# A change to a kernel

A Trainium2 kernel in raw Bass. Each change is traced through the code before it is run; then its result is given, and at the end why.

## The inputs

From the reference program:

~~~python
kernel_name = 'mk_sandwich_d2_jaxref_r8_17b099'
~~~

The reference program's inputs, by name, type and shape:

~~~text
L0_attn_x: float32 [16, 512, 128]
L0_attn_Wq: float32 [128, 128]
L0_attn_bq: float32 [128]
L0_attn_Wkd: float32 [128, 64]
L0_attn_bkd: float32 [64]
L0_attn_Wku: float32 [32, 256]
L0_attn_bku: float32 [256]
L0_attn_Wo: float32 [128, 128]
L0_attn_bo: float32 [128]
L0_ffn_g1: float32 [128]
L0_ffn_be1: float32 [128]
L0_ffn_mix_w: float32 [128, 128]
L0_ffn_mix_b: float32 [128]
L0_ffn_g2: float32 [128]
L0_ffn_be2: float32 [128]
L0_ffn_router_w: float32 [128, 8]
L0_ffn_w1: float32 [8, 128, 512]
L0_ffn_b1: float32 [8, 512]
L0_ffn_w2: float32 [8, 512, 128]
L0_ffn_b2: float32 [8, 128]
L1_attn_Wq: float32 [128, 128]
L1_attn_Wk: float32 [128, 128]
L1_attn_Wv: float32 [128, 128]
L1_attn_Wo: float32 [128, 128]
L1_ffn_gate_w: float32 [14, 128]
L1_ffn_w1: float32 [14, 128, 256]
L1_ffn_b1: float32 [14, 256]
L1_ffn_w2: float32 [14, 256, 128]
L1_ffn_b2: float32 [14, 128]
~~~

## The kernel

This version passes the check below. Parts that the changes do not touch are left out, as marked.

~~~python
from contextlib import ExitStack
import concourse.bass as bass
from concourse import mybir
F32 = mybir.dt.float32
BF16 = mybir.dt.bfloat16
I32 = mybir.dt.int32
U32 = mybir.dt.uint32
ALU = mybir.AluOpType
ACT = mybir.ActivationFunctionType
AX = mybir.AxisListType.X
P = 128
B, T, C = 16, 512, 128
H, D = 16, 8
TT = T // P
PAIRS = H // 2
SCALE = D ** -0.5
EPS = 1e-5
NB = 3
# ... lines 19 to 21 left out
SLOTS = TT * (H // 4)
GROUPS = 2 * SLOTS
# ... lines 24 to 29 left out
def has(b):
    return not isinstance(b, int) or 0 <= b < B
def begun(count):
    return not isinstance(count, int) or count > 0
class Attention:
    def __init__(self, stack, ctx, nc, x_sb):
        def sb(name, shape, dt=F32):
            return stack.enter_context(nc.sbuf_tensor(name, shape, dt))
        def sem(name):
            return ctx.enter_context(nc.semaphore(name))
# ... lines 40 to 43 left out
        self.probs = sb("probs", [P, 4, 2, T])
# ... lines 45 to 61 left out
        self.rstd = sb("rstd", [P, 2, TT])
# ... lines 63 to 102 left out
def attention_tensor(pe, nc, A, W, R, Q=None):
    mm, tr = nc.tensor.matmul, nc.tensor.transpose
    layer = R.layer
    first = layer * B
# ... lines 107 to 110 left out
        cur, nxt, new = turn, (turn + 1) % NB, (turn + 2) % NB
# ... lines 112 to 237 left out
        for slot in range(SLOTS):
# ... lines 239 to 297 left out
def attention_scalar(act, nc, A, W, R, Q=None):
    do = nc.scalar.activation
    layer = R.layer
    first = layer * B
# ... lines 302 to 334 left out
        for slot in range(SLOTS):
# ... lines 336 to 396 left out
def attention_vector(dve, nc, A, W, R, Q=None):
    v = nc.vector
    layer = R.layer
    first = layer * B
    schedule = max_schedule()
    def body(n, turn):
        now = n + first
        cur, nxt, new = turn, (turn + 1) % NB, (turn + 2) % NB
# ... lines 405 to 451 left out
        def add_attention():
            for t in range(TT):
                rows = A.x[:, (n - 1) * TT + t, :]
                last = v.scalar_tensor_tensor(rows, A.y[:, t, :], A.rstd[:, 1, t:t + 1], rows, ALU.mult, ALU.add)
            last.then_inc(A.x_ready, 1)
# ... lines 457 to 464 stand in the diff
            if slot == 8 and has(n - 2) and layer == 0:
# ... lines 466 to 523 left out
def attention_gpsimd(pool, nc, A, W, R, Q=None):
    g_ = nc.gpsimd
    layer = R.layer
    first = layer * B
    def body(n, turn):
        now = n + first
        cur, nxt = turn, (turn + 1) % NB
# ... lines 531 to 556 left out
        for slot in range(SLOTS):
# ... lines 558 to 587 left out
            if slot == 3 and has(n - 2) and layer == 0:
# ... lines 589 to 596 stand in the diff
def attention_sync(sp, nc, A, W, R, Q, X):
    layer = R.layer
    first = layer * B
    wide = PAIRS * T
    def body(n, turn):
        now = n + first
        cur, nxt, new = turn, (turn + 1) % NB, (turn + 2) % NB
# ... lines 604 to 629 left out
        if isinstance(n, int) and n == B + 1:
            sp.wait_ge(A.scores_full, GROUPS * (first + B))
            load_weights(sp, nc, R, X, W)
        if has(n + 3) and layer == 1:
            collect_load(sp, Q, W, n + 3)
# ... lines 635 to 641 stand in the diff
                sp.dma_start(W.kept[b].rearrange("(t p) c -> p t c", p=P), src).then_inc(R.kept_written, 16)
        if has(n + 2) and begun(LOADS * (now + 2)):
            sp.wait_ge(A.stack_loaded, LOADS * (now + 2))
            sp.sem_inc(W.passed, 1)
# ... lines 646 to 655 left out
        if has(n + 2):
            sp.wait_ge(A.parts_written, 2 * WRITES * (now + 3))
            sp.sem_inc(W.passed, 1)
            if begun(GROUPS * now):
                sp.wait_ge(A.scores_full, GROUPS * now)
                sp.sem_inc(W.passed, 1)
            if isinstance(n, int) and n == -2:
                sp.wait_ge(A.rows_set, layer + 1)
            for half in range(2):
# ... lines 665 to 672 stand in the diff
    sp.dma_start(W.stack_dram[0, ALIBI_ROW:64], W.q_rows).then_inc(A.rows_written, 16)
    sp.dma_start(W.stack_dram[1, ALIBI_ROW:64], W.k_rows[layer]).then_inc(A.rows_written, 16)
    sp.wait_ge(A.rows_written, 32 * (layer + 1))
    sp.sem_inc(W.passed, 1)
    sweep(sp, body, -2 if layer == 0 else -3)
TOP = 2
TILES = B * TT
# ... lines 680 to 689 stand in the diff
        self.norms = 2 if layer == 0 else 1
        def sb(name, shape):
            return ctx.enter_context(nc.sbuf_tensor(f"{name}{layer}", shape, F32))
        def sem(name):
            return ctx.enter_context(nc.semaphore(f"r{layer}_{name}"))
        (self.normed, self.second, self.total, self.got, self.kept, self.rows) = (bufs[name] for name in
            "normed second total got kept rows".split())
        (self.turned, self.square_sum, self.rstd, self.neg_top, self.prob) = (bufs[name] for name in
            "turned square_sum rstd neg_top prob".split())
        (self.sum, self.best, self.best_at, self.best_f, self.hot, self.chosen) = (bufs[name] for name in
# ... lines 700 to 715 stand in the diff
         self.chosen_ready) = (sem(name) for name in
            "ft_full ft_ready logits_full less_ready exp_ready chosen_ready".split())
# ... lines 718 to 726 stand in the diff
            (self.n_ready, self.gain_step, self.gain_ready, self.total_ready, self.nt_full) = (sem(name) for name in
# ... lines 728 to 734 stand in the diff
    return {name: ctx.enter_context(nc.semaphore("r_" + name)) for name in names.split()}
def routing_buffers(ctx, nc):
    def sb(name, shape, dt=F32):
        return ctx.enter_context(nc.sbuf_tensor("route_" + name, shape, dt))
    shared = sb("shared", [P, TT * (TOP + 1), C])
# ... lines 740 to 756 stand in the diff
    )
def spread(ap, axis, shape):
    return ap.unsqueeze(axis).to_broadcast(shape)
def tiles_mean_var(dve, nc, R, src, stats, mean_var, step_sem, count, var_sem):
    for t in range(TT):
        last = nc.vector.bn_stats(stats[:, t, :], src(t))
# ... lines 763 to 766 left out
        last = nc.vector.bn_aggr(mean_var[:, t, :], stats[:, t, :])
# ... lines 768 to 770 left out
        last = nc.vector.tensor_scalar(dst(t), src(t), mean_var[:, t, 0:1], rstd[:, t:t + 1],
                                       ALU.subtract, ALU.mult)
    return last
class RouteVector:
    CHOICE_STEPS = (8, 11)
    def __init__(self, dve, nc, R, A, W):
        self.dve, self.nc, self.R, self.A, self.W = dve, nc, R, A, W
    def x_norm(self, b, turn):
        dve, nc, R, A = self.dve, self.nc, self.R, self.A
# ... lines 780 to 783 left out
# ... lines 784 to 790 stand in the diff
    def mixed(self, b):
        dve, nc, R, W = self.dve, self.nc, self.R, self.W
# ... lines 793 to 802 left out
    def logits(self, b):
        dve, nc, R, W = self.dve, self.nc, self.R, self.W
        E = R.n
        step = self.CHOICE_STEPS[R.layer] * b
# ... lines 807 to 813 left out
        dve, nc, R = self.dve, self.nc, self.R
        v, E = nc.vector, R.n
        step = self.CHOICE_STEPS[R.layer] * b + 1
# ... lines 817 to 843 left out
        weight = R.weight[:, bass.ds(b * TT, TT), :]
# ... lines 845 to 854 left out
    def take_ranks(self, b):
        dve, nc, R, W = self.dve, self.nc, self.R, self.W
        v, E = nc.vector, R.n
        ranks = W.misc[:, 0:TT * E].rearrange("p (t e) -> p t e", t=TT)
        dve.wait_ge(R.ranks_full, b + 1)
        v.tensor_tensor(R.rank[:, :, 0:E], ranks, spread(W.regions[:, 0:E], 1, [P, TT, E]),
                        ALU.add).then_inc(R.ranks_taken, 1)
# ... lines 862 to 868 stand in the diff
        dve.wait_ge(R.place_step, step + 1)
        v.tensor_reduce(R.row_f[:, :, :], R.hot_rank[:, :, :, 0:E], AX.X, ALU.add).then_inc(R.place_step, 1)
# ... lines 871 to 881 stand in the diff
    count = R.norms * b + k + 1
    rstd = R.rstd[:, 2 * k, :]
    pool.wait_ge(R.var, count)
    pool.sem_inc(W.passed, 1)
# ... lines 886 to 894 left out
def route_gpsimd_gain(pool, nc, R, W, b):
    g_ = nc.gpsimd
    rstd, gain, total = R.rstd[:, 0, :], R.rstd[:, 1, :], R.square_sum[:, 0, :]
# ... lines 898 to 908 left out
    g_.tensor_tensor(gain, gain, W.minus_half[:, 0:TT], ALU.pow).then_inc(R.gain_ready, 1)
def route_gpsimd_shift(pool, nc, R, W, b):
# ... lines 911 to 913 left out
    nc.gpsimd.tensor_tensor(R.second[:, :, :], R.normed[:, :, :], spread(W.be1[:, :], 1, [P, TT, C]),
# ... lines 915 to 921 stand in the diff
    for t in range(TT):
        last = nc.tensor.transpose(W.misc[:, t * P:(t + 1) * P], R.normed[:, t, :], W.ident[:, :])
# ... lines 924 to 928 left out
        rows = slice(t * P, (t + 1) * P)
        last = nc.tensor.matmul(W.misc[:, rows], R.turned[:, rows], W.mix[:, :], start=True, stop=True)
    last.then_inc(R.mix_full, 1)
    return R.sum_ready, b + 1
# ... lines 933 to 939 stand in the diff
    E = R.n
# ... lines 941 to 945 left out
        last = nc.tensor.matmul(W.misc[:, t * E:(t + 1) * E], R.turned[:, t * P:(t + 1) * P],
                                W.router[R.layer][:, :], start=R.layer == 1, stop=True, skip_group_check=True)
# ... lines 948 to 950 left out
    mm, E = nc.tensor.matmul, R.n
# ... lines 952 to 968 left out
        last = nc.scalar.activation(R.turned[:, t * P:(t + 1) * P], src(t), ACT.Square, bias=bias(t),
                                    accum_out=R.square_sum[:, k, t:t + 1])
# ... lines 971 to 987 left out
def scatter(pool, nc, R, W, b, turn, k):
    t, j = divmod(k, TOP)
    if k == 0:
        pool.wait_ge(R.row_ready, b + 1)
        pool.sem_inc(W.passed, 1)
        pool.wait_ge(R.rows_ready, b + 1)
# ... lines 994 to 1012 stand in the diff
    got, kept = R.got[buf], R.kept[buf]
# ... lines 1014 to 1020 stand in the diff
            last = v.scalar_tensor_tensor(kept[:, t, :], got[:, t, j, :], R.weight[:, b * TT + t, j:j + 1],
                                          kept[:, t, :], ALU.mult, ALU.add)
        last.then_inc(R.got_step, 1)
        dve.wait_ge(R.got_step, step + 1 + j)
# ... lines 1025 to 1031 left out
def collect_add(dve, nc, R, A, b, buf=0):
    step = (COLLECT_STEPS + R.layer) * b + 3 + R.layer
    kept = lambda t: R.kept[buf][:, t, :]
# ... lines 1035 to 1037 left out
    rows = A.x[:, bass.ds(b * TT, TT), :]
    nc.vector.tensor_tensor(rows, rows, R.kept[buf][:, :, :], ALU.add).then_inc(R.x_collected, 1)
def collect_rstd(pool, nc, R, W, b):
    pool.wait_ge(R.got_var, b + 1)
    pool.sem_inc(W.passed, 1)
    nc.gpsimd.tensor_scalar(R.got_rstd[:, :], R.got_mean_var[:, :, 1], EPS, None, ALU.add).then_inc(R.got_eps, 1)
    pool.wait_ge(R.got_eps, b + 1)
    nc.gpsimd.tensor_tensor(R.got_rstd[:, :], R.got_rstd[:, :], W.minus_half[:, 0:TT],
                            ALU.pow).then_inc(R.got_rstd_ready, 1)
def collect_load(sp, R, W, b, buf=0, bufs=1):
    if begun(b + 1 - bufs):
# ... lines 1049 to 1054 stand in the diff
        def sb(name, shape, dt=F32):
            return stack.enter_context(nc.sbuf_tensor(f"x{R.layer}_{name}", shape, dt))
# ... lines 1057 to 1070 stand in the diff
        self.before = before
def tile_events(ctx, nc):
    def sem(name):
        return ctx.enter_context(nc.semaphore("x_" + name))
# ... lines 1075 to 1091 stand in the diff
    return not isinstance(s, int) or 0 <= s < R.slots
def expert_of(eng, R, s):
    return eng.value_load(R.table[0:1, 0, bass.ds(s, 1)], min_val=0, max_val=R.n - 1)
# ... lines 1095 to 1100 stand in the diff
            i = (k + 2) % 2
# ... lines 1102 to 1112 stand in the diff
                last = mm(W.s_ps[:, i, f * P:(f + 1) * P], X.tile_w1[:, i, f * P:(f + 1) * P],
                          X.rows_t[:, i, :], start=True, stop=True)
# ... lines 1115 to 1165 stand in the diff
            i = (k + 2) % 2
            dve.wait_ge(X.turned_full, c + 3)
# ... lines 1168 to 1199 stand in the diff
        c = s + X.before
        if is_slot(R, s + AHEAD):
            row = sp.value_load(R.table[0:1, 1, bass.ds(s + AHEAD, 1)], min_val=0,
                                max_val=R.n * REGION + (R.n - 1) * P)
# ... lines 1204 to 1210 stand in the diff
    mm = nc.tensor.matmul
    E, S = R.n, R.slots
    pe.wait_ge(R.seen_ready, B + 1)
# ... lines 1214 to 1219 left out
    mm(W.misc[0:1, 320:320 + S], R.tiles[0:E, 1:2], R.marks[0:E, 0:S], start=True, stop=True).then_inc(R.table_full, 1)
def table_vector(dve, nc, R, W):
    v = nc.vector
    E, S = R.n, R.slots
    step = R.table_start
    dve.wait_ge(R.counts_full, R.layer + 1)
# ... lines 1226 to 1281 stand in the diff
def load_weights(sp, nc, R, X, W):
    w1, b1, w2_dram, b2 = W.experts[R.layer]
    w2, bias1, bias2 = X.tail[:, :, 0:R.chunks * C], X.tail[:, :, R.chunks * C:R.chunks * (C + 1)], X.tail[:, :, R.chunks * (C + 1):]
    sp.dma_start(X.w1[:, :, :], w1.rearrange("e p f -> p e f")).then_inc(X.weights_loaded, 16)
# ... lines 1286 to 1307 left out
    shift = W.be1
# ... lines 1309 to 1320 left out
        last = v.tensor_reduce(W.row_means[:, k:k + 1], tile[:, :], AX.X, ALU.add)
# ... lines 1322 to 1326 left out
        last = v.tensor_scalar(tile[:, :], tile[:, :], W.row_means[:, k:k + 1], None, ALU.subtract)
# ... lines 1328 to 1335 left out
def fold_experts_vector(dve, nc, R, X, W):
    dve.wait_ge(W.experts_full, 1)
    bias = X.tail[:, :, R.chunks * C:R.chunks * (C + 1)]
    nc.vector.tensor_tensor(bias, bias, W.s_ps[:, 0, 0:R.n * R.chunks].rearrange("p (e f) -> p e f", f=R.chunks),
# ... lines 1340 to 1345 stand in the diff
            return ctx.enter_context(nc.semaphore(name))
# ... lines 1347 to 1349 left out
        def sb(stack, name, shape, dt=F32):
            return stack.enter_context(nc.sbuf_tensor(name + "_sb", shape, dt))
        def constant(name, ap, rows=None):
            if rows is not None:
                ap = ap.partition_broadcast(rows)
            tile = sb(ctx, name, list(ap.shape), ap.dtype)
            loads.append((tile, ap))
            return tile
# ... lines 1358 to 1365 stand in the diff
        (W.wkd, W.wku, W.wk1, W.wv1, W.bq, W.bk) = (constant(name, weights[name]) for name in
            "wkd wku wk1 wv1 bq bk".split())
        (W.bkd, W.mix) = (constant(name, weights[name]) for name in
            "bkd mix".split())
        (W.bo, W.be1, W.mix_b) = (constant(name, weights[name], P) for name in
            "bo be1 mix_b".split())
        W.columns, W.row_means, W.router_bias = sb(ctx, "columns", [P, 5]), sb(ctx, "row_means", [P, 5]), sb(ctx, "router_bias", [1, 8])
        for k, name in enumerate("bv be1 g1 g2 be2".split()):
            loads.append((W.columns[:, k:k + 1], weights[name].unsqueeze(1)))
        W.q_rows, W.k_rows = consts["q_rows"], consts["k_rows"]
        W.experts = weights["experts"]
        def dram(name, shape, dt=F32):
            return nc.dram_tensor(name, shape, dt, kind="Internal").ap()
# ... lines 1379 to 1392 stand in the diff
        all_loaded = (constants_loaded, 16 * len(loads))
        bufs = routing_buffers(ctx, nc)
        bufs["passed"] = W.passed
        bufs.update(table_events(ctx, nc))
        tiles = tile_events(ctx, nc)
        R = []
        for layer in range(2):
            experts, _, width = weights["experts"][layer][0].shape
            R.append(Routing(ctx, nc, bufs, layer, experts, width, R[0].table_steps if layer == 1 else 0,
                             R[0].weights_loads if layer == 1 else 0))
        with ExitStack() as stack:
            A = Attention(stack, ctx, nc, x_sb)
        X = []
        for layer in range(2):
            with ExitStack() as stack:
                X.append(Experts(stack, nc, R[layer], tiles, R[0].slots if layer == 1 else 0))
# ... lines 1409 to 1420 left out
        W.wait_for_x = wait_for_x
# ... lines 1422 to 1425 left out
        def _(sp):
            for b in range(2):
                sp.dma_start(x_sb[:, b * TT:(b + 1) * TT, :], x_view[:, b * TT:(b + 1) * TT, :]).then_inc(x_first, 16)
            for tile, ap in loads[0::2]:
# ... lines 1430 to 1435 stand in the diff
                experts_sync(sp, nc, R[layer], X[layer], W)
                experts_done(sp, R[layer], X[layer])
            def body(b, k, i):
                if has(b + 1):
                    collect_load(sp, R[1], W, b + 1, (k + 1) % 2, 2)
                if has(b - 1):
                    sp.wait_ge(R[1].x_collected, b)
# ... lines 1443 to 1449 stand in the diff
        def _(pe):
# ... lines 1451 to 1468 left out
                experts_scalar(act, nc, R[layer], X[layer], W)
# ... lines 1470 to 1475 stand in the diff
            for layer in range(2):
# ... lines 1477 to 1479 left out
                table_vector(dve, nc, R[layer], W)
# ... lines 1481 to 1498 stand in the diff
        def _(pool):
# ... lines 1500 to 1519 stand in the diff
    lead = a.shape[:-1]
# ... lines 1521 to 1526 left out
    at = np.arange(P)
# ... lines 1528 to 1533 left out
    for half in range(2):
        bias = slopes[half::2][:, None] * np.arange(T)[None, :] / SCALE
# ... lines 1536 to 1539 left out
    slots = TOP * TILES + MAX_E
    return dict(
        ident=np.eye(P, dtype=f), ident16=np.eye(P).astype(bf16),
        causal=np.where(at[None, :] > at[:, None], NEG, 0.0).astype(bf16),
        before=(at[:, None] < at[None, :]).astype(bf16), ones16=np.ones((P, P)).astype(bf16),
        ones32=np.ones((P, 2), f), zeros=np.zeros((P, C), f),
        upto=(np.arange(MAX_E)[:, None] <= np.arange(MAX_E)[None, :]).astype(f),
        partition=at[:, None].astype(f), numbers=np.tile(np.arange(slots, dtype=f), (P, 1)),
        regions=np.tile(np.arange(MAX_E, dtype=f) * REGION, (P, 1)), minus_half=np.full((P, 8), -0.5, f),
# ... lines 1549 to 1585 left out
~~~

## The check

Each version is built for the chip and then run in the instruction-level simulator with its race detector on. The run must end, and the outputs must be finite and agree with the reference within bounds. A version can fail by a data race, a semaphore race, a deadlock, NaN or inf, wrong values, a read of memory that it has not written, or a refusal by the build. The simulator fills memory that was never written with NaN and refuses most reads of bytes that still belong to an earlier tile. The race detector takes semaphore waits and drains, with what follows from them, as order. Queue order serves between TensorE's matmuls and transposes, except in the row-tile case below; on another engine it does not order a compute instruction's write after an earlier compute instruction's read, whatever the distance. It also counts as data races, when nothing orders them, two engines on one PSUM bank and 32-partition quadrant, reads included; two matmuls from different row tiles of one tiling mode into one bank and quadrant; and two Pool instructions in which different Q7 cores both read or both write the same 16 partitions, the cores being counted from each operand's start partition. A wait on an engine's compute instruction covers its earlier compute instructions. Most reads of SBUF or PSUM bytes last written under another tensor's name are refused, padding included.

## Change 1, to the kernel above

~~~diff
--- before.py
+++ after.py
@@ -457,8 +457,6 @@
         def x_in(t):
             return A.x[:, (n + 2) * TT + t, :]
         for slot in range(SLOTS):
-            if slot == 0 and has(n + 3) and layer == 1:
-                collect_index(dve, nc, Q, n + 3, turn)
             groups = schedule[slot] if has(n + 1) else []
             for ph, g in groups[:1]:
                 take_max(ph, g)
@@ -589,8 +587,6 @@
                 route_gpsimd_gain(pool, nc, R, W, n - 2)
             if slot >= 8 and has(n - 3):
                 scatter(pool, nc, R, W, n - 3, cur, slot - 8)
-            if 1 <= slot <= 8 and has(n + 3) and layer == 1:
-                gather(pool, nc, Q, W, n + 3, turn, slot - 1)
             if slot == 13 and has(n + 3) and layer == 1:
                 collect_rstd(pool, nc, Q, W, n + 3)
     sweep(pool, body, -2 if layer == 0 else -3)
@@ -635,7 +631,7 @@
         if has(n):
             maxima(1, now, cur)
         if has(n - 2):
-            b, src = n - 2, R.total[:, :, :] if layer == 0 else R.rows[:, nxt, :, :]
+            b, src = n - 2, R.total[:, :, :] if layer == 0 else R.rows[:, nxt, :, 0:C]
             if layer == 1:
                 sp.wait_ge(R.rows_ready, b + 1)
                 sp.sem_inc(W.passed, 1)
@@ -665,8 +661,11 @@
                 rows = slice(64 * half, 64 * half + 64)
                 sp.dma_start(A.q_stack[rows, new, :, :], W.stack_dram[0, :, half]).then_inc(A.stack_loaded, 16)
                 sp.dma_start(A.k_stack[rows, new, half, :, :], W.stack_dram[1, :, half]).then_inc(A.stack_loaded, 16)
-    sp.dma_start(W.sorted_in[R.n * REGION:R.n * REGION + R.n * P, :].rearrange("(e p) c -> p e c", p=P),
-                 spread(W.zeros[:, :], 1, [P, R.n, C])).then_inc(R.zeroed, 16)
+    spare = W.sorted_in[R.n * REGION:R.n * REGION + R.n * P, :].rearrange("(e p) c -> p e c", p=P)
+    for half in range(2):
+        sp.dma_start(spare[:, :, half * C // 2:(half + 1) * C // 2],
+                     spread(W.pads[:, 0, 0:C // 2], 1, [P, R.n, C // 2])).then_inc(R.zeroed, 16)
+    sp.dma_start(spare[:, :, C:ROW], W.spare[:, 0:R.n, :]).then_inc(R.zeroed, 16)
     if begun(first):
         sp.wait_ge(A.x_ready, first)
         sp.sem_inc(W.passed, 1)
@@ -680,10 +679,11 @@
 REGION = B * T + P
 MOVES = 16 * TT * TOP
 MAX_E = 14
+ROW = C + 2
 class Routing:
     def __init__(self, ctx, nc, bufs, layer, experts, width, table_steps, earlier_loads):
         self.layer, self.n, self.width = layer, experts, width
-        self.table_start, self.table_steps = table_steps, table_steps + 12 + 2 * (experts - 1)
+        self.table_start, self.table_steps = table_steps, table_steps + 8
         self.chunks = width // P
         self.slots = TOP * TILES + experts
         self.weights_loads = 16 * (experts + 3) + earlier_loads
@@ -700,16 +700,16 @@
             "sum best best_at best_f hot chosen".split())
         (self.seen, self.new, self.rank, self.hot_rank, self.row_f, self.row) = (bufs[name] for name in
             "seen new rank hot_rank row_f row".split())
-        (self.got_row, self.got_stats, self.got_mean_var, self.got_rstd, self.gap_i, self.gap) = (bufs[name] for name in
-            "got_row got_stats got_mean_var got_rstd gap_i gap".split())
-        (self.shift, self.tiles, self.tiles_i, self.marks, self.table_f, self.table) = (bufs[name] for name in
-            "shift tiles tiles_i marks table_f table".split())
+        (self.got_stats, self.got_mean_var, self.got_rstd) = (bufs[name] for name in
+            "got_stats got_mean_var got_rstd".split())
+        (self.tiles, self.tiles_i, self.marks, self.table_f, self.table) = (bufs[name] for name in
+            "tiles tiles_i marks table_f table".split())
         (self.pad_row, self.passed, self.table_step, self.counts_full, self.tiles_ready,
          self.cum_full) = (bufs[name] for name in
             "pad_row passed table_step counts_full tiles_ready cum_full".split())
         (self.marks_ready, self.table_full, self.table_ready, self.pad_ready) = (bufs[name] for name in
             "marks_ready table_full table_ready pad_ready".split())
-        self.row_all, self.weight = (sb(name, [P, TILES, TOP]) for name in ("row_all", "weight"))
+        self.weight = sb("weight", [P, TILES, TOP])
         (self.place_step, self.choice_step, self.var, self.rstd_ready, self.eps_added, self.step, self.rows_ready) = (sem(name) for name in
             "place_step choice_step var rstd_ready eps_added step rows_ready".split())
         (self.ft_full, self.ft_ready, self.logits_full, self.less_ready, self.exp_ready,
@@ -718,9 +718,9 @@
         (self.ranks_full, self.ranks_taken, self.row_ready, self.seen_ready, self.scattered,
          self.kept_written) = (sem(name) for name in
             "ranks_full ranks_taken row_ready seen_ready scattered kept_written".split())
-        (self.index_ready, self.got_step, self.got_var, self.got_eps, self.got_rstd_ready,
+        (self.got_step, self.got_var, self.got_eps, self.got_rstd_ready,
          self.x_collected) = (sem(name) for name in
-            "index_ready got_step got_var got_eps got_rstd_ready x_collected".split())
+            "got_step got_var got_eps got_rstd_ready x_collected".split())
         (self.padded, self.zeroed) = (sem(name) for name in
             "padded zeroed".split())
         if layer == 0:
@@ -728,7 +728,7 @@
                 "n_ready gain_step gain_ready total_ready nt_full".split())
             (self.nt_ready, self.mix_full, self.sum_ready) = (sem(name) for name in
                 "nt_ready mix_full sum_ready".split())
-        self.gathered = [ctx.enter_context(nc.semaphore(f"r{layer}_gathered{i}")) for i in range(layer + 1)]
+        self.got_loaded = [ctx.enter_context(nc.semaphore(f"r{layer}_got_loaded{i}")) for i in range(layer + 1)]
         self.kept_loaded = [ctx.enter_context(nc.semaphore(f"r{layer}_kept_loaded{i}")) for i in range(layer + 1)]
 def table_events(ctx, nc):
     names = "table_step counts_full tiles_ready cum_full marks_ready table_full table_ready pad_ready"
@@ -740,17 +740,16 @@
     return dict(
         normed=shared[:, 0:TT, :], second=shared[:, TT:2 * TT, :], total=shared[:, 2 * TT:3 * TT, :],
         got=[shared[:, 0:2 * TT, :].rearrange("p (t j) c -> p t j c", j=TOP)], kept=[shared[:, 2 * TT:3 * TT, :]],
-        rows=sb("rows", [P, NB, TT, C]), turned=sb("turned", [P, T]),
+        rows=sb("rows", [P, NB, TT, ROW]), turned=sb("turned", [P, T]),
         square_sum=sb("square_sum", [P, 2, TT]), rstd=sb("rstd", [P, 3, TT]),
         neg_top=sb("neg_top", [P, TT]), prob=sb("prob", [P, TT, MAX_E]), sum=sb("sum", [P, TT]),
         best=sb("best", [P, TT, 8]), best_at=sb("best_at", [P, TT, 8], U32), best_f=sb("best_f", [P, TT, TOP]),
         hot=sb("hot", [P, TT, TOP, MAX_E]), chosen=sb("chosen", [P, TT, MAX_E], BF16),
         seen=sb("seen", [P, MAX_E], BF16), new=sb("new", [P, MAX_E]), rank=sb("rank", [P, TT, MAX_E]),
         hot_rank=sb("hot_rank", [P, TT, TOP, MAX_E]), row_f=sb("row_f", [P, TT, TOP]),
-        row=sb("row", [P, NB, TT, TOP], U32), got_row=sb("got_row", [P, NB, TT, TOP], U32),
+        row=sb("row", [P, NB, TT, TOP], U32),
         got_stats=sb("got_stats", [P, TT, 6]), got_mean_var=sb("got_mean_var", [P, TT, 2]),
         got_rstd=sb("got_rstd", [P, TT]),
-        gap_i=sb("gap_i", [P, 2, MAX_E], I32), gap=sb("gap", [P, MAX_E]), shift=sb("shift", [P, TILES * TOP]),
         tiles=sb("tiles", [MAX_E, 4]), tiles_i=sb("tiles_i", [MAX_E, 2], I32),
         marks=sb("marks", [MAX_E, TOP * TILES + MAX_E]), table_f=sb("table_f", [1, 2, TOP * TILES + MAX_E]),
         table=sb("table", [1, 2, TOP * TILES + MAX_E], I32), pad_row=sb("pad_row", [P, MAX_E], U32),
@@ -784,7 +783,7 @@
         elif begun(b):
             dve.wait_ge(R.total_ready, b)
         for t in range(TT):
-            out = R.rows[:, turn, t, :] if R.layer == 1 else R.normed[:, t, :]
+            out = R.rows[:, turn, t, 0:C] if R.layer == 1 else R.normed[:, t, :]
             last = nc.vector.tensor_scalar(out, A.x[:, b * TT + t, :], A.minus_mean[:, bass.ds(b * TT + t, 1)],
                                            R.rstd[:, 0, t:t + 1], ALU.add, ALU.mult)
         last.then_inc(R.rows_ready if R.layer == 1 else R.n_ready, 1)
@@ -862,7 +861,7 @@
     def place(self, b, turn):
         dve, nc, R, W = self.dve, self.nc, self.R, self.W
         v, E = nc.vector, R.n
-        step = 4 * b
+        step = 3 * b
         dve.wait_ge(R.ranks_taken, b + 1)
         v.tensor_tensor(R.hot_rank[:, :, :, 0:E], R.hot[:, :, :, 0:E],
                         spread(R.rank[:, :, 0:E], 2, [P, TT, TOP, E]), ALU.mult).then_inc(R.place_step, 1)
@@ -871,11 +870,11 @@
         dve.wait_ge(R.place_step, step + 2)
         if begun(MOVES * b):
             dve.wait_ge(R.scattered, MOVES * b)
+        v.tensor_copy(R.rows[:, turn, :, C], W.token[:, bass.ds(b * TT, TT)])
+        v.tensor_copy(R.rows[:, turn, :, C + 1], R.best_f[:, :, 0])
         v.tensor_copy(R.row[:, turn, :, :], R.row_f[:, :, :]).then_inc(R.row_ready, 1)
-        v.tensor_copy(R.row_all[:, bass.ds(b * TT, TT), :], R.row_f[:, :, :]).then_inc(R.place_step, 1)
+        v.tensor_reduce(R.new[:, 0:E], R.chosen[:, :, 0:E].rearrange("p t e -> p e t"), AX.X, ALU.add).then_inc(R.place_step, 1)
         dve.wait_ge(R.place_step, step + 3)
-        v.tensor_reduce(R.new[:, 0:E], R.chosen[:, :, 0:E].rearrange("p t e -> p e t"), AX.X, ALU.add).then_inc(R.place_step, 1)
-        dve.wait_ge(R.place_step, step + 4)
         v.tensor_tensor(R.seen[:, 0:E], R.seen[:, 0:E], R.new[:, 0:E], ALU.add).then_inc(R.seen_ready, 1)
 def route_gpsimd_rstd(pool, nc, R, W, b, k):
     g_ = nc.gpsimd
@@ -915,7 +914,7 @@
                             ALU.add).then_inc(R.total_ready, 1)
 def route_gpsimd_rows(pool, nc, R, W, b, turn):
     pool.wait_ge(R.rstd_ready, 2 * b + 2)
-    nc.gpsimd.tensor_tensor(R.rows[:, turn, :, :], R.total[:, :, :], spread(R.rstd[:, 2, :], 2, [P, TT, C]),
+    nc.gpsimd.tensor_tensor(R.rows[:, turn, :, 0:C], R.total[:, :, :], spread(R.rstd[:, 2, :], 2, [P, TT, C]),
                             ALU.mult).then_inc(R.rows_ready, 1)
 def route_turn_n(pe, nc, R, W, b):
     pe.wait_ge(R.n_ready, b + 1)
@@ -933,7 +932,7 @@
 def route_turn_rows(pe, nc, R, W, b, turn):
     pe.wait_ge(R.rows_ready, b + 1)
     for t in range(TT):
-        last = nc.tensor.transpose(W.misc[:, t * P:(t + 1) * P], R.rows[:, turn, t, :], W.ident[:, :])
+        last = nc.tensor.transpose(W.misc[:, t * P:(t + 1) * P], R.rows[:, turn, t, 0:C], W.ident[:, :])
     last.then_inc(R.ft_full, 1)
     return R.ft_ready, b + 1
 def route_logits(pe, nc, R, W, b):
@@ -994,19 +993,6 @@
         pool.sem_inc(W.passed, 1)
     pool.indirect_dma_start(W.sorted_in, bass.IndirectOffsetOnAxis(ap=R.row[:, turn, t, j:j + 1], axis=0),
                             R.rows[:, turn, t, :], None).then_inc(R.scattered, 16)
-def gather(pool, nc, R, W, b, turn, k, buf=0, bufs=1):
-    t, j = divmod(k, TOP)
-    if k == 0:
-        pool.wait_ge(R.index_ready, b + 1)
-        pool.sem_inc(W.passed, 1)
-        if begun(b + 1 - bufs):
-            pool.wait_ge(R.got_var, b + 1 - bufs)
-            pool.sem_inc(W.passed, 1)
-    pool.indirect_dma_start(R.got[buf][:, t, j, :], None, W.sorted_out[0:R.slots * P, :],
-                            bass.IndirectOffsetOnAxis(ap=R.got_row[:, turn, t, j:j + 1], axis=0)
-                            ).then_inc(R.gathered[buf], 16)
-def collect_index(dve, nc, R, b, turn):
-    nc.vector.tensor_copy(R.got_row[:, turn, :, :], R.row_all[:, bass.ds(b * TT, TT), :]).then_inc(R.index_ready, 1)
 COLLECT_STEPS = 4
 def collect_sum(dve, nc, R, W, b, buf=0, use=None, parts=(0, 1)):
     v = nc.vector
@@ -1014,7 +1000,7 @@
     step = (COLLECT_STEPS + R.layer) * b
     use = b if use is None else use
     if parts[0] == 0:
-        dve.wait_ge(R.gathered[buf], MOVES * (use + 1))
+        dve.wait_ge(R.got_loaded[buf], 16 * (use + 1))
         dve.wait_ge(R.kept_loaded[buf], 16 * (use + 1))
     for j in parts:
         for t in range(TT):
@@ -1049,6 +1035,8 @@
         sp.wait_ge(R.x_collected, b + 1 - bufs)
         sp.sem_inc(W.passed, 1)
     sp.dma_start(R.kept[buf][:, :, :], W.kept[b].rearrange("(t p) c -> p t c", p=P)).then_inc(R.kept_loaded[buf], 16)
+    sp.dma_start(R.got[buf][:, :, :, :], W.token_out[bass.ds(b * (TOP * T), TOP * T), :]
+                 .rearrange("(t p j) c -> p t j c", p=P, j=TOP)).then_inc(R.got_loaded[buf], 16)
 class Experts:
     def __init__(self, stack, nc, R, events, before):
         F, n = R.width, R.n
@@ -1057,14 +1045,13 @@
         self.w1 = sb("w1", [P, n, F])
         self.tail = sb("tail", [P, n, R.chunks * C + R.chunks + C])
         self.tile_w1 = sb("tile_w1", [P, 2, F])
-        self.tile_tail = sb("tile_tail", [P, 4, R.chunks * C + R.chunks + C])
-        self.rows = sb("rows", [P, 4, C])
+        self.rows = sb("rows", [P, 8, ROW])
+        self.ids = sb("ids", [P, 4], U32)
         self.rows_t = sb("rows_t", [P, 2, P])
         self.hidden = sb("hidden", [P, 4, F])
         self.out = sb("out", [P, 4, C])
-        (self.weights_loaded, self.turned_full, self.turned_ready, self.up_full, self.w1_ready,
-         self.tail_ready) = (events[name] for name in
-            "weights_loaded turned_full turned_ready up_full w1_ready tail_ready".split())
+        (self.weights_loaded, self.turned_full, self.turned_ready, self.up_full, self.w1_ready) = (events[name] for name in
+            "weights_loaded turned_full turned_ready up_full w1_ready".split())
         (self.hidden_ready, self.down_full, self.out_ready, self.rows_loaded,
          self.out_written) = (events[name] for name in
             "hidden_ready down_full out_ready rows_loaded out_written".split())
@@ -1075,17 +1062,20 @@
     names = "weights_loaded turned_full turned_ready up_full w1_ready hidden_ready down_full out_ready"
     events = {name: sem(name) for name in names.split()}
     events["rows_loaded"] = [sem(f"rows_loaded{i}") for i in range(4)]
-    events["tail_ready"] = [sem(f"tail_ready{i}") for i in range(2)]
     events["out_written"] = [sem(f"out_written{i}") for i in range(4)]
     return events
-def tile_sweep(eng, R, body, ahead):
+def tile_sweep(eng, R, body, ahead, forget=None):
     lo, hi = 8, R.slots - ahead
     hi -= (hi - lo) % 8
     for s in range(-ahead, lo):
         body(s, s, 0)
+    if forget:
+        forget()
     with eng.Fori(0, (hi - lo) // 8) as i:
         for k in range(lo, lo + 8):
             body(i * 8 + k, k, i * 2)
+    if forget:
+        forget()
     for s in range(hi, R.slots):
         body(s, s, 0)
 def is_slot(R, s):
@@ -1095,6 +1085,7 @@
 def experts_tensor(pe, nc, R, X, W):
     mm, tr = nc.tensor.matmul, nc.tensor.transpose
     turned = [W.o_ps, W.misc]
+    pe.wait_ge(*R.weights_there)
     def body(s, k, i4):
         c = s + X.before
         if is_slot(R, s + 2):
@@ -1102,11 +1093,10 @@
             pe.wait_ge(X.rows_loaded[(k + 2) % 4], 4 * X.before + 16 * (i4 + (k + 2) // 4 + 1))
             if begun(c + 1):
                 pe.wait_ge(X.turned_ready, c + 1)
-            tr(turned[i][:, 0:P], X.rows[:, (k + 2) % 4, :], W.ident[:, :]).then_inc(X.turned_full, 1)
+            tr(turned[i][:, 0:P], X.rows[:, (k + 2) % 8, 0:C], W.ident[:, :]).then_inc(X.turned_full, 1)
         if is_slot(R, s + 1):
             i = (k + 1) % 2
             pe.wait_ge(X.w1_ready, c + 2)
-            pe.wait_ge(X.turned_ready, c + 2)
             if begun(c):
                 pe.wait_ge(X.hidden_ready, c)
             for f in range(R.chunks):
@@ -1115,51 +1105,43 @@
             last.then_inc(X.up_full, 1)
         if is_slot(R, s - 1):
             i = (k - 1) % 2
-            pe.wait_ge(X.tail_ready[i], X.before // 2 + i4 * 2 + (k - 1) // 2 + 1)
+            e = expert_of(pe, R, s - 1)
             pe.wait_ge(X.hidden_ready, c)
             if begun(c - 2):
                 pe.wait_ge(X.out_ready, c - 2)
             for f in range(R.chunks):
                 last = mm(W.m_ps[:, i, 0:C], X.hidden[:, (k - 1) % 4, f * P:(f + 1) * P],
-                          X.tile_tail[:, (k - 1) % 4, f * C:(f + 1) * C],
+                          X.tail[:, bass.ds(e, 1), f * C:(f + 1) * C].rearrange("p a f -> p (a f)"),
                           start=(f == 0), stop=(f == R.chunks - 1))
             last.then_inc(X.down_full, 1)
     tile_sweep(pe, R, body, 2)
     body(R.slots, R.slots, 0)
 def experts_scalar(act, nc, R, X, W):
     func = ACT.Silu if R.layer == 0 else ACT.Gelu
+    act.wait_ge(*R.weights_there)
     def body(s, k, i4):
         c = s + X.before
         if is_slot(R, s + 1):
             i = (k + 1) % 2
-            act.wait_ge(X.tail_ready[(k + 1) % 2], X.before // 2 + i4 * 2 + (k + 1) // 2 + 1)
+            e = expert_of(act, R, s + 1)
             act.wait_ge(X.up_full, c + 2)
             if begun(c - 2):
                 act.wait_ge(X.down_full, c - 2)
+                act.sem_inc(W.passed, 1)
             for f in range(R.chunks):
                 last = nc.scalar.activation(X.hidden[:, (k + 1) % 4, f * P:(f + 1) * P], W.s_ps[:, i, f * P:(f + 1) * P], func,
-                                            bias=X.tile_tail[:, (k + 1) % 4, R.chunks * C + f:R.chunks * C + f + 1])
+                                            bias=X.tail[:, bass.ds(e, 1), R.chunks * C + f])
             last.then_inc(X.hidden_ready, 1)
-        if is_slot(R, s + 2) and k % 2 == 1:
-            e = expert_of(act, R, s + 2)
-            act.wait_ge(*R.weights_there)
-            if begun(c - 1):
-                act.wait_ge(X.out_ready, c - 1)
-                act.sem_inc(W.passed, 1)
-            nc.scalar.activation(X.tile_tail[:, (k + 2) % 4, :], X.tail[:, bass.ds(e, 1), :]
-                                 .rearrange("p a f -> p (a f)"), ACT.Copy).then_inc(X.tail_ready[k % 2], 1)
-        if is_slot(R, s - 2):
-            act.wait_ge(X.out_ready, c - 1)
-            act.sem_inc(W.passed, 1)
-            act.dma_start(W.sorted_out[bass.ds((s - 2) * P, P), :], X.out[:, (k - 2) % 4, :]
-                          ).then_inc(X.out_written[(k - 2) % 4], 16)
     tile_sweep(act, R, body, 2)
-    for s in range(R.slots, R.slots + 2):
-        body(s, s, 0)
 def experts_vector(dve, nc, R, X, W):
     v = nc.vector
     turned = [W.o_ps, W.misc]
     dve.wait_ge(*R.weights_there)
+    known = {}
+    def expert(s, k):
+        if k not in known:
+            known[k] = expert_of(dve, R, s)
+        return known[k]
     def body(s, k, i4):
         c = s + X.before
         if is_slot(R, s + 2):
@@ -1168,32 +1150,34 @@
             if begun(c + 1):
                 dve.wait_ge(X.up_full, c + 1)
             v.tensor_copy(X.rows_t[:, i, :], turned[i][:, 0:P]).then_inc(X.turned_ready, 1)
-            if k % 2 == 0:
-                e = expert_of(dve, R, s + 2)
-                if begun(c - 1):
-                    dve.wait_ge(X.out_ready, c - 1)
-                v.tensor_copy(X.tile_tail[:, (k + 2) % 4, :], X.tail[:, bass.ds(e, 1), :]
-                              .rearrange("p a f -> p (a f)")).then_inc(X.tail_ready[k % 2], 1)
+            e = expert(s + 2, k + 2)
+            v.tensor_copy(X.tile_w1[:, i, :], X.w1[:, bass.ds(e, 1), :].rearrange("p a f -> p (a f)")).then_inc(X.w1_ready, 1)
         if is_slot(R, s - 1):
+            b = (k - 1) % 4
+            e = expert(s - 1, k - 1)
             dve.wait_ge(X.down_full, c)
             if begun(s - 4):
-                dve.wait_ge(X.out_written[(k - 1) % 4], 4 * X.before + 16 * (i4 + (k - 1) // 4))
-            v.tensor_tensor(X.out[:, (k - 1) % 4, :], W.m_ps[:, (k - 1) % 2, 0:C],
-                            X.tile_tail[:, (k - 1) % 4, R.chunks * (C + 1):], ALU.add).then_inc(X.out_ready, 1)
-    tile_sweep(dve, R, body, 2)
+                dve.wait_ge(X.out_written[b], 4 * X.before + 16 * (i4 + (k - 1) // 4))
+                dve.sem_inc(W.passed, 1)
+            v.scalar_tensor_tensor(X.ids[:, b:b + 1], X.rows[:, (k - 1) % 8, C + 1:C + 2], W.numbers[:, bass.ds(e, 1)],
+                                   X.rows[:, (k - 1) % 8, C:C + 1], ALU.not_equal, ALU.add)
+            v.tensor_tensor(X.out[:, b, :], W.m_ps[:, (k - 1) % 2, 0:C],
+                            X.tail[:, bass.ds(e, 1), R.chunks * (C + 1):].rearrange("p a f -> p (a f)"),
+                            ALU.add).then_inc(X.out_ready, 1)
+            del known[k - 1]
+    tile_sweep(dve, R, body, 2, known.clear)
     body(R.slots, R.slots, 0)
 def experts_gpsimd(pool, nc, R, X, W):
-    pool.wait_ge(*R.weights_there)
     def body(s, k, i4):
         c = s + X.before
-        if is_slot(R, s + 2):
-            e = expert_of(pool, R, s + 2)
-            if begun(c + 1):
-                pool.wait_ge(X.up_full, c + 1)
-                pool.sem_inc(W.passed, 1)
-            nc.gpsimd.tensor_copy(X.tile_w1[:, (k + 2) % 2, :], X.w1[:, bass.ds(e, 1), :]
-                                  .rearrange("p a f -> p (a f)")).then_inc(X.w1_ready, 1)
+        if is_slot(R, s - 1):
+            b = (k - 1) % 4
+            pool.wait_ge(X.out_ready, c)
+            pool.sem_inc(W.passed, 1)
+            pool.indirect_dma_start(W.token_out, bass.IndirectOffsetOnAxis(ap=X.ids[:, b:b + 1], axis=0),
+                                    X.out[:, b, :], None).then_inc(X.out_written[b], 16)
     tile_sweep(pool, R, body, 2)
+    body(R.slots, R.slots, 0)
 AHEAD = 5
 def experts_sync(sp, nc, R, X, W):
     def body(s, k, i4):
@@ -1204,7 +1188,10 @@
             if begun(s + AHEAD - 3):
                 sp.wait_ge(X.turned_full, c + AHEAD - 3)
                 sp.sem_inc(W.passed, 1)
-            sp.dma_start(X.rows[:, (k + AHEAD) % 4, :], W.sorted_in[bass.ds(row, P), :]
+            if begun(s - 2):
+                sp.wait_ge(X.out_ready, c - 2)
+                sp.sem_inc(W.passed, 1)
+            sp.dma_start(X.rows[:, (k + AHEAD) % 8, :], W.sorted_in[bass.ds(row, P), :]
                          ).then_inc(X.rows_loaded[(k + AHEAD) % 4], 16)
     tile_sweep(sp, R, body, AHEAD)
 def table_tensor(pe, nc, R, W):
@@ -1226,56 +1213,38 @@
     v.tensor_tensor(R.rank[:, 0, 0:E], W.misc[:, 8:8 + E], W.regions[:, 0:E], ALU.add).then_inc(R.table_step, 1)
     dve.wait_ge(R.table_step, step + 1)
     v.tensor_scalar(R.pad_row[:, 0:E], R.rank[:, 0, 0:E], W.partition[:, 0:1], None, ALU.add).then_inc(R.pad_ready, 1)
-    v.tensor_scalar(R.gap_i[:, 0, 0:E], W.misc[:, 8:8 + E], float(P - 1), None, ALU.add).then_inc(R.table_step, 1)
+    v.tensor_scalar(R.tiles_i[0:E, 0:1], W.misc[0:E, 0:1], float(P - 1), None, ALU.add).then_inc(R.table_step, 1)
     dve.wait_ge(R.table_step, step + 2)
-    v.tensor_scalar(R.tiles_i[0:E, 0:1], W.misc[0:E, 0:1], float(P - 1), None, ALU.add).then_inc(R.table_step, 1)
+    v.tensor_scalar(R.tiles_i[0:E, 1:2], R.tiles_i[0:E, 0:1], 7, None, ALU.logical_shift_right).then_inc(R.table_step, 1)
     dve.wait_ge(R.table_step, step + 3)
-    v.tensor_scalar(R.tiles_i[0:E, 1:2], R.tiles_i[0:E, 0:1], 7, None, ALU.logical_shift_right).then_inc(R.table_step, 1)
-    dve.wait_ge(R.table_step, step + 4)
     v.tensor_copy(R.tiles[0:E, 1:2], R.tiles_i[0:E, 1:2]).then_inc(R.tiles_ready, 1)
     dve.wait_ge(R.cum_full, R.layer + 1)
     v.tensor_copy(R.tiles[0:E, 2:3], W.misc[0:E, 64:65]).then_inc(R.table_step, 1)
-    dve.wait_ge(R.table_step, step + 5)
+    dve.wait_ge(R.table_step, step + 4)
     v.tensor_scalar(R.marks[0:E, 0:S], W.numbers[0:E, 0:S], R.tiles[0:E, 2:3], None, ALU.is_ge).then_inc(R.marks_ready, 1)
     dve.wait_ge(R.table_full, R.layer + 1)
     expert, before = R.table_f[0:1, 0, 0:S], R.table_f[0:1, 1, 0:S]
     v.tensor_copy(expert, W.misc[0:1, 128:128 + S]).then_inc(R.table_step, 1)
+    dve.wait_ge(R.table_step, step + 5)
+    v.tensor_tensor(before, W.numbers[0:1, 0:S], W.misc[0:1, 320:320 + S], ALU.subtract).then_inc(R.table_step, 1)
     dve.wait_ge(R.table_step, step + 6)
-    v.tensor_tensor(before, W.numbers[0:1, 0:S], W.misc[0:1, 320:320 + S], ALU.subtract).then_inc(R.table_step, 1)
+    v.tensor_scalar(before, before, float(P), None, ALU.mult).then_inc(R.table_step, 1)
     dve.wait_ge(R.table_step, step + 7)
-    v.tensor_scalar(before, before, float(P), None, ALU.mult).then_inc(R.table_step, 1)
+    v.scalar_tensor_tensor(before, expert, float(REGION), before, ALU.mult, ALU.add).then_inc(R.table_step, 1)
     dve.wait_ge(R.table_step, step + 8)
-    v.scalar_tensor_tensor(before, expert, float(REGION), before, ALU.mult, ALU.add).then_inc(R.table_step, 1)
-    dve.wait_ge(R.table_step, step + 9)
     v.tensor_scalar(R.table[0:1, 0, 0:S], expert, float(E - 1), None, ALU.min)
     v.tensor_copy(R.table[0:1, 1, 0:S], before).then_inc(R.table_ready, 1)
-def result_rows(dve, nc, R, W):
-    v, E = nc.vector, R.n
-    step = R.table_start + 9
-    gap, rows = R.gap[:, 0:E], R.row_all[:, :, :].rearrange("p t j -> p (t j)")
-    v.tensor_scalar(R.gap_i[:, 1, 0:E], R.gap_i[:, 0, 0:E], 7, None, ALU.logical_shift_right).then_inc(R.table_step, 1)
-    dve.wait_ge(R.table_step, step + 1)
-    v.tensor_copy(gap, R.gap_i[:, 1, 0:E]).then_inc(R.table_step, 1)
-    dve.wait_ge(R.table_step, step + 2)
-    v.tensor_scalar(gap, gap, -float(P), float(REGION), ALU.mult, ALU.add).then_inc(R.table_step, 1)
-    dve.wait_ge(R.table_step, step + 3)
-    for e in range(E - 1, 0, -1):
-        v.scalar_tensor_tensor(R.shift[:, :], rows, float(e * REGION),
-                               R.gap[:, e - 1:e].to_broadcast([P, TILES * TOP]), ALU.is_ge, ALU.mult).then_inc(R.table_step, 1)
-        dve.wait_ge(R.table_step, step + 3 + 2 * (E - e) - 1)
-        v.tensor_tensor(rows, rows, R.shift[:, :], ALU.subtract).then_inc(R.table_step, 1)
-        dve.wait_ge(R.table_step, step + 3 + 2 * (E - e))
 def table_gpsimd(pool, nc, R, W):
     pool.wait_ge(R.pad_ready, R.layer + 1)
     for e in range(R.n):
         pool.indirect_dma_start(W.sorted_in, bass.IndirectOffsetOnAxis(ap=R.pad_row[:, e:e + 1], axis=0),
-                                W.zeros[:, :], None).then_inc(R.padded, 16)
+                                W.pads[:, 0:e + 2:e + 1, :], None).then_inc(R.padded, 16)
 def table_wait(eng, R, loads=False):
     eng.wait_ge(R.table_ready, R.layer + 1)
     if loads:
         eng.wait_ge(R.scattered, MOVES * B)
         eng.wait_ge(R.padded, 16 * R.n)
-        eng.wait_ge(R.zeroed, 16)
+        eng.wait_ge(R.zeroed, 48)
 def experts_done(eng, R, X):
     for i in range(4):
         eng.wait_ge(X.out_written[i], 4 * X.before + 16 * ((R.slots - i + 3) // 4))
@@ -1340,6 +1309,19 @@
                             ALU.add)
     nc.vector.tensor_scalar(X.w1[:, :, :], X.w1[:, :, :], W.columns[:, 3:4], None,
                             ALU.mult).then_inc(W.experts_folded, 1)
+def route_rows_vector(dve, nc, W):
+    v = nc.vector
+    for k in range(3):
+        first = (0, TOP * B * T, TOP * B * T + 2 * MAX_E * P)[k]
+        last = v.tensor_scalar(W.token_first[:, k:k + 1], W.partition[:, :], 2.0, float(first), ALU.mult, ALU.add)
+    v.memset(W.spare[:, :, :], 0.0)
+    v.memset(W.pads[:, :, :], 0.0).then_inc(W.token_set, 1)
+    dve.wait_ge(W.token_set, 1)
+    numbers = W.numbers[:, 0:MAX_E].unsqueeze(2)
+    v.tensor_scalar(W.token[:, :], W.numbers[:, 0:TILES], 2.0 * P, W.token_first[:, 0:1], ALU.mult, ALU.add)
+    v.tensor_scalar(W.pads[:, 1:1 + MAX_E, ROW // 2 - 2:ROW // 2 - 1], numbers, 2.0 * P, W.token_first[:, 1:2], ALU.mult, ALU.add)
+    v.tensor_scalar(W.spare[:, :, 0:1], numbers, 2.0 * P, W.token_first[:, 2:3], ALU.mult, ALU.add).then_inc(W.token_set, 1)
+    dve.wait_ge(W.token_set, 2)
 def sandwich(nc, x, consts, weights, out):
     with ExitStack() as ctx:
         def sem(name):
@@ -1358,8 +1340,10 @@
         x_sb = sb(ctx, "x", [P, TILES, C])
         (W.ident, W.ident16, W.causal, W.before, W.ones16, W.ones32) = (constant(name, consts[name]) for name in
             "ident ident16 causal before ones16 ones32".split())
-        (W.zeros, W.upto, W.partition, W.numbers, W.regions, W.minus_half) = (constant(name, consts[name]) for name in
-            "zeros upto partition numbers regions minus_half".split())
+        (W.upto, W.partition, W.numbers, W.regions, W.minus_half) = (constant(name, consts[name]) for name in
+            "upto partition numbers regions minus_half".split())
+        W.pads, W.spare = sb(ctx, "pads", [P, 1 + MAX_E, ROW // 2]), sb(ctx, "spare", [P, MAX_E, 2])
+        W.token, W.token_first = sb(ctx, "token", [P, TILES]), sb(ctx, "token_first", [P, 3])
         W.wq = [constant(f"wq{i}", weights[f"wq{i}"]) for i in range(2)]
         W.wo = [constant(f"wo{i}", weights[f"wo{i}"]) for i in range(2)]
         W.router = [constant(f"router{i}", weights[f"router{i}"]) for i in range(2)]
@@ -1379,14 +1363,14 @@
         W.stack_dram = dram("stack_dram", [2, 64, 2, PAIRS, T], BF16)
         W.max_dram = dram("max_dram", [2, 24, T], BF16)
         W.kept = dram("kept_dram", [B, T, C])
-        W.sorted_in = dram("sorted_in", [MAX_E * (REGION + P), C])
-        W.sorted_out = dram("sorted_out", [(TOP * TILES + MAX_E) * P, C])
+        W.sorted_in = dram("sorted_in", [MAX_E * (REGION + P), ROW])
+        W.token_out = dram("token_out", [TOP * B * T + 4 * MAX_E * P, C])
         W.s_ps = ctx.enter_context(nc.psum_tensor("s_ps", [P, 4, T], F32))
         W.m_ps = ctx.enter_context(nc.psum_tensor("m_ps", [P, 2, T], F32))
         W.o_ps = ctx.enter_context(nc.psum_tensor("o_ps", [P, T], F32))
         W.misc = ctx.enter_context(nc.psum_tensor("misc", [P, T], F32))
         constants_loaded, x_first, x_rest, stored = (sem(s) for s in ("constants_loaded", "x_first", "x_rest", "stored"))
-        W.passed = sem("passed")
+        W.passed, W.token_set = sem("passed"), sem("token_set")
         W.fold_full, W.fold_step, W.folded = (sem(s) for s in
             ("fold_full", "fold_step", "folded"))
         W.experts_full, W.experts_folded = sem("experts_full"), sem("experts_folded")
@@ -1430,6 +1414,7 @@
                 sp.dma_start(tile[:], ap).then_inc(constants_loaded, 16)
             sp.dma_start(x_sb[:, 2 * TT:, :], x_view[:, 2 * TT:, :]).then_inc(x_rest, 16)
             sp.wait_ge(*all_loaded)
+            sp.wait_ge(W.token_set, 2)
             for layer in range(2):
                 attention_sync(sp, nc, A, W, R[layer], R[0], X[layer])
                 table_wait(sp, R[layer], True)
@@ -1443,7 +1428,7 @@
                     sp.sem_inc(W.passed, 1)
                     sp.dma_start(out_view[:, bass.ds((b - 1) * TT, TT), :],
                                  x_sb[:, bass.ds((b - 1) * TT, TT), :]).then_inc(stored, 16)
-            R[1].kept = last_kept
+            R[1].got, R[1].kept = last_got, last_kept
             final_sweep(sp, body)
             sp.wait_ge(stored, 16 * B)
         @block.tensor
@@ -1470,6 +1455,7 @@
         @block.vector
         def _(dve):
             dve.wait_ge(*all_loaded)
+            route_rows_vector(dve, nc, W)
             fold_vector(dve, nc, W)
             dve.wait_ge(W.folded, 1)
             R[1].kept = bufs["kept"]
@@ -1481,18 +1467,12 @@
                 table_wait(dve, R[layer])
                 if layer == 0:
                     fold_experts_vector(dve, nc, R[0], X[0], W)
-                result_rows(dve, nc, R[layer], W)
                 experts_vector(dve, nc, R[layer], X[layer], W)
             experts_done(dve, R[1], X[1])
             R[1].got, R[1].kept = last_got, last_kept
             def body(b, k, i):
-                if isinstance(b, int) and b < 0:
-                    collect_index(dve, nc, R[1], 0, 0)
-                    collect_index(dve, nc, R[1], 1, 1)
                 if has(b):
                     collect_sum(dve, nc, R[1], W, b, k % 2, i + k // 2)
-                    if has(b + 2):
-                        collect_index(dve, nc, R[1], b + 2, k % 2)
                     collect_add(dve, nc, R[1], A, b, k % 2)
             final_sweep(dve, body)
         @block.gpsimd
@@ -1500,20 +1480,13 @@
             pool.wait_ge(*all_loaded)
             pool.wait_ge(W.folded, 1)
             for layer in range(2):
-                if layer == 1:
-                    experts_done(pool, R[0], X[0])
                 attention_gpsimd(pool, nc, A, W, R[layer], R[0])
                 table_gpsimd(pool, nc, R[layer], W)
                 table_wait(pool, R[layer])
                 experts_gpsimd(pool, nc, R[layer], X[layer], W)
-            experts_done(pool, R[1], X[1])
-            R[1].got = last_got
             def body(b, k, i):
-                for copy in range(TT * TOP):
-                    if has(b + 1):
-                        gather(pool, nc, R[1], W, b + 1, (k + 1) % 2, copy, (k + 1) % 2, 2)
-                    if has(b) and copy == TT * TOP - 1:
-                        collect_rstd(pool, nc, R[1], W, b)
+                if has(b):
+                    collect_rstd(pool, nc, R[1], W, b)
             final_sweep(pool, body)
 def heads_apart(a, np):
     a = np.asarray(a)
~~~

### Trace

1. The diff in order.
 - Removed: `collect_index` and `gather` from the attention sweeps.
 - `attention_sync`: the kept source is narrowed to `0:C`. The spare rows get three DMAs on `R.zeroed`.
 - `Routing`: `ROW = 130`, table steps +8. `row_all`, `got_row`, gap and shift buffers and `index_ready` go. `gathered` becomes `got_loaded`. `rows` is 130 wide.
 - `place`: two tag copies, three steps per batch.
 - `collect_load`: also loads `got` from `W.token_out`.
 - `Experts`: `tile_tail` goes, `rows` has 8 buffers, `ids` is new. Weights are read at register offset `e`. Vector fills `tile_w1`, and Pool scatters the outputs.
 - Table code is renumbered and `result_rows` removed. `route_rows_vector` is new, with `token_set`, `pads`, `spare`, `token` and `token_first`.
 - Main blocks: SP takes `last_got`; Pool loses both `experts_done` waits and the final gathers.

2. Token numbers. `token_first[:,0]` is 2p, and `W.token` adds 256 per tile, so tile 0, partition 5 gives 10 and tile 63, partition 127 gives 16382. `ids` is `(first != e) + token`, so it is 10 for the first choice and 11 for the second. `collect_load` reads `"(t p j) c -> p t j c"` from b·1024, row 2·token + j. The numbering agrees with the weight index j, and every value is far below 2^24.

3. Tags of padding. `W.pads[:, 0:e+2:e+1, :]` picks blocks 0 and e+1, which is 2×65 = 130 values. The tag stands at block index 63, hence 65+63 = 128 = C, and column 129 is 0. For e=13, p=127 the number is 16384+3328+254 = 19966, plus 1. Spare tags start at 16384+3584 = 19968 and end at 23550, plus 1. `token_out` has 16384+7168 = 23552 rows, so all are in bounds. The spare area's columns 0..127 come in two halves from zero block 0, and 128..129 from `W.spare`. Three DMAs give the 48 waited for. Whether the builder takes a two-block source against a 130-wide indirect row is not printed. The element counts match, and that is all the lines show.

4. First writers. `token_first` and both memsets precede the increment of `token_set` to 1. Vector waits for 1 before reading or overwriting them, and for 2 before going on. SP waits for 2 before its first read of `pads` and `spare`. Pool reads `pads` only after `pad_ready`, a later Vector increment. Removing `zeros` from `loads` also lowers `16 * len(loads)`. No cycle arises, because SP queues its constant loads before that wait.

5. `place`. Batch 0: `hot_rank` makes 1, `row_f` 2, `new` 3, and the wait for 3 precedes `seen`. Batch 1 starts at step 3 and ends at 6. The tag copies stand before the copy that increments `row_ready`, so `scatter` sees them. The wait on `scattered` for 128·b protects the old buffer. Could the tag writes meet the kept DMA or the transposes of the same rows? Those read `0:C` and the copies write C and C+1, so the bytes are disjoint. `best_f` is read before the `place_step` waits that separate it from the next batch.

6. Table steps: rank 1, tiles_i 2, shift 3, tiles 4, expert 5, before 6, times 7, plus region 8. Eight increments meet waits 1..8, and layer 1 starts at 8.

7. Row buffers. SP at s loads slot s+5 into one of 8. At s=3 it overwrites slot 0's buffer and waits `out_ready >= c-2` = 1, which slot 0's addition signals after the `ids` instruction read the tags. Four semaphores for eight buffers: slot 4 shares with slot 0, and at s=-1 the wait `turned_full >= 1` follows PE's wait for slot 0's load. In a middle trip, s=20, slot 25 waits for `turned_full` 22, so slot 21 has landed. Only one load per semaphore is in flight.

8. `tile_w1`. For slot s+2 Vector waits `up_full >= c+1`, which means slot s, the same parity, has been consumed. PE dropped `turned_ready >= c+2`, but `w1_ready >= c+2` comes from a later Vector instruction and covers the `rows_t` copy.

9. Hidden, PSUM and down. Act for slot s+1 waits `down_full >= c-2`, so the buffer of slot s-3 is free. PE for `s_ps[i]` waits `hidden_ready >= c`, which frees slot s-1's bank. The down product waits `hidden_ready >= c`, and `out_ready >= c-2` frees slot s-3 in `m_ps`. Each pair of engines on one bank is ordered.

10. PE's new `expert_of` reads `R.table`. Its first use is at s=1, after `w1_ready` waits that follow Vector's table write. Act used the table before. For weights, PE, Act and Vector wait on `weights_there`, which also gated the old readers of `w1` and `tail`. Operands at register offsets start at partition 0, and `bass.ds` already served Vector scalars. The PE block itself is left out.

11. The `known` cache. After k=7 it holds 7, 8, 9 and is cleared. The traced loop loads 10 and reloads 7 at k=8, then reloads 8 and 9. From k=11 it uses 10 onward. It is cleared again before the tail, so no stale register value crosses an iteration.

12. Output ring. For slot 4 (s=5), `out_written[0]` must reach 16·(4//4) = 16, slot 0's DMA. In the loop, s=8i+k gives 2i+(k-1)//4, the same count. `ids[b]` is protected by that wait too. Pool waits `out_ready >= c`, whose instruction follows the `ids` write. Pool's last body handles slot slots-1.

13. Removed `experts_done(pool, R[0])`: can Pool start layer 1 over an `X.out` still being read? Its printed work at n=-3 is `collect_rstd`, which waits `got_var`. That needs Vector's `got_loaded`, issued by SP after `experts_done(sp)`. Any preamble writer is in left-out lines and cannot be judged. Act lost its final `out_ready` waits; its attention work hangs on the same x chain as far as printed.

14. `got` reuse. Layer 0 has one buffer, and the load of b waits `x_collected >= b`. In the final sweep there are two, and b waits `x_collected >= b-1`, after the sum of b-2. Waits of 16·(use+1) match one DMA per use. SP now changes `R[1].got` while it is being traced; Vector's layer-1 collection uses `Q = R[0]`, so it is not misled.

15. Space. Persistent buffers gain about 3900+112+256+12+96 bytes and lose about 2.3 KB. In the expert stack rows gain 2112, and `tile_tail`, four buffers of chunks·C+chunks+C floats, goes. The total cannot be formed from the printed lines.

16. Weighing. No printed fault was found. The riskiest new access is the eightfold `X.rows` ring read late by Vector, closed by `sp.wait_ge(X.out_ready, c - 2)`. The remaining doubts are the split source of the pad scatter and unseen layer-1 preambles. The forecast is that the version will pass.

Verdict before the run: it passes the check (chance of passing: 73 in 100).

### Result

The version was refused by the build.

~~~text
AssertionError: indirect_dma_start: the in_ AP [[975, 128], [65, 2], [1, 65]] is on the non-indexed side and has 3 dims, but the non-indexed side may have at most two, [partitions, one contiguous run]. For a deeper pattern TRN2 leaves rows unwritten or writes the wrong cells. Merge the free dims (for example `t[:].rearrange("p a b -> p (a b)")`), drop a size-1 dim, or issue one indirect DMA per run.
  line 1556, in kernel: sandwich(nc, aps["x"], {name: aps[name] for name in constants}, weights, out)
  line 1478, in sandwich: @block.gpsimd
  line 1484, in _: table_gpsimd(pool, nc, R[layer], W)
  line 1240, in table_gpsimd: pool.indirect_dma_start(W.sorted_in, bass.IndirectOffsetOnAxis(ap=R.pad_row[:, e:e + 1], axis=0),
~~~

## Trying a fix

The message refuses the pad scatter in `table_gpsimd`. Its source `W.pads[:, 0:e + 2:e + 1, :]` takes blocks 0 and e+1 of 65 values from a row of 15·65 = 975, hence `[[975, 128], [65, 2], [1, 65]]`. The printed step 65 is that of e = 0, and every e above it leaves a real gap, so merging dims cannot serve. Change 1 put this source in place of `W.zeros[:, :]`; step 3 left its legality open. Each e needs one run of 130 with its tag at 128. Fourteen separate rows would cost 7280 bytes per partition. Windows that start at e over one 143-wide row, tags at C+e, cost 572. Earlier tags then lie in the pad data, which only discarded output rows use. The sources in `scatter` and `experts_gpsimd` are already single runs.

~~~diff
--- before.py
+++ after.py
@@ -665,5 +665,5 @@
     for half in range(2):
         sp.dma_start(spare[:, :, half * C // 2:(half + 1) * C // 2],
-                     spread(W.pads[:, 0, 0:C // 2], 1, [P, R.n, C // 2])).then_inc(R.zeroed, 16)
+                     spread(W.pads[:, 0:C // 2], 1, [P, R.n, C // 2])).then_inc(R.zeroed, 16)
     sp.dma_start(spare[:, :, C:ROW], W.spare[:, 0:R.n, :]).then_inc(R.zeroed, 16)
     if begun(first):
@@ -1239,5 +1239,5 @@
     for e in range(R.n):
         pool.indirect_dma_start(W.sorted_in, bass.IndirectOffsetOnAxis(ap=R.pad_row[:, e:e + 1], axis=0),
-                                W.pads[:, 0:e + 2:e + 1, :], None).then_inc(R.padded, 16)
+                                W.pads[:, e:e + ROW], None).then_inc(R.padded, 16)
 def table_wait(eng, R, loads=False):
     eng.wait_ge(R.table_ready, R.layer + 1)
@@ -1316,9 +1316,9 @@
         last = v.tensor_scalar(W.token_first[:, k:k + 1], W.partition[:, :], 2.0, float(first), ALU.mult, ALU.add)
     v.memset(W.spare[:, :, :], 0.0)
-    v.memset(W.pads[:, :, :], 0.0).then_inc(W.token_set, 1)
+    v.memset(W.pads[:, :], 0.0).then_inc(W.token_set, 1)
     dve.wait_ge(W.token_set, 1)
     numbers = W.numbers[:, 0:MAX_E].unsqueeze(2)
     v.tensor_scalar(W.token[:, :], W.numbers[:, 0:TILES], 2.0 * P, W.token_first[:, 0:1], ALU.mult, ALU.add)
-    v.tensor_scalar(W.pads[:, 1:1 + MAX_E, ROW // 2 - 2:ROW // 2 - 1], numbers, 2.0 * P, W.token_first[:, 1:2], ALU.mult, ALU.add)
+    v.tensor_scalar(W.pads[:, C:C + MAX_E], W.numbers[:, 0:MAX_E], 2.0 * P, W.token_first[:, 1:2], ALU.mult, ALU.add)
     v.tensor_scalar(W.spare[:, :, 0:1], numbers, 2.0 * P, W.token_first[:, 2:3], ALU.mult, ALU.add).then_inc(W.token_set, 1)
     dve.wait_ge(W.token_set, 2)
@@ -1343,5 +1343,5 @@
         (W.upto, W.partition, W.numbers, W.regions, W.minus_half) = (constant(name, consts[name]) for name in
             "upto partition numbers regions minus_half".split())
-        W.pads, W.spare = sb(ctx, "pads", [P, 1 + MAX_E, ROW // 2]), sb(ctx, "spare", [P, MAX_E, 2])
+        W.pads, W.spare = sb(ctx, "pads", [P, ROW + MAX_E - 1]), sb(ctx, "spare", [P, MAX_E, 2])
         W.token, W.token_first = sb(ctx, "token", [P, TILES]), sb(ctx, "token_first", [P, 3])
         W.wq = [constant(f"wq{i}", weights[f"wq{i}"]) for i in range(2)]
~~~

Every pad source is now `[[143, 128], [1, 130]]`, and e = 13 ends exactly at column 143. Column 129 holds the next tag or 0, so the id is the tag plus 0 or 1, still a padding row of `token_out`. Columns 0..63 stay zero for the spare rows, and `pads` shrinks by 3328 bytes. Pad activations may be large but finite. The refusal came early in the build, so faults in the expert loops may still show; passing is more likely than not. Chance of passing: 70 in 100.

The patched version passed the check.

The run confirms that the overlapping windows build and that the version passes the simulated check; it was not run on a chip. The patch cures the fault for the check and adds no wait. It gives up pad rows that are zero before their tag. The sentence "The refusal came early in the build" is wrong: the traceback puts the refusal in `@block.gpsimd`, which stands after the four other engines' blocks. The values of pad activations were not examined alone.

## Why change 1 failed

The rule comes from the message: on an indirect DMA the non-indexed side may have at most two dims, partitions and one contiguous run. Before the change `W.zeros[:, :]` met it, with one run of C elements for every expert. The assertion fires while `table_gpsimd` is traced. At e = 0 the two blocks touch, yet the slice still keeps its block axis.

On a chip. The build refuses this version, so no program exists and nothing reaches a chip.

The trace in hindsight. Step 3 went wrong. It reached the exact operand, counted 2×65 = 130, and wrote "The element counts match, and that is all the lines show". The lines showed more: the slice keeps a block axis besides partitions and columns, and its step is e + 1 blocks. The form of the source was left as an open question because its size fitted the row.

The removed line passed `W.zeros[:, :]`, and `scatter` and the new `token_out` scatter pass `R.rows[:, turn, t, :]` and `X.out[:, b, :]`: each is partitions plus one run. Among the printed indirect sources the pad source was the only one that differed. Step 16 named it as a doubt, yet ranked the `X.rows` ring as the riskiest access.

Steps 2, 5, 6, 7 and 12 hold on recount. So does step 3's arithmetic for the tags, whose values the patched version keeps while it changes where the pad tags stand in `W.pads`.

To carry over. When a change gives an indirect DMA a new source or destination, write out the [step, count] pairs of the non-indexed side and require partitions plus one contiguous run; a matching element count does not suffice.
